# A change to a kernel

A Trainium2 kernel in raw Bass for eight cores. Each change is traced through the code before it is run; then its result is given, and at the end why.

## The reference

~~~python
import numpy as np
import jax
import jax.numpy as jnp
def _softmax(x, axis=-1):
    return jax.nn.softmax(x, axis=axis)
def _gelu(x):
    return jax.nn.gelu(x, approximate=True)
def _silu(x):
    return jax.nn.silu(x)
def _sigmoid(x):
    return jax.nn.sigmoid(x)
def _layernorm(x, axis=-1, eps=1e-05):
    m = jnp.mean(x, axis=axis, keepdims=True)
    v = jnp.var(x, axis=axis, keepdims=True)
    return (x - m) / jnp.sqrt(v + eps)
def _scatter_add(tgt, idx, src, axis=0):
    return tgt.at[idx].add(src)
def _segment_sum(src, seg, n):
    return jax.ops.segment_sum(src, seg, n)
kernel_name = 'mk_prb_d1_jaxref_r4_9d6eb3'
def setup_inputs(seed: int=0):
    np.random.seed(seed)
    _w = jnp.asarray
    def _L0_attn_setup():
        import jax, jax.numpy as jnp
        import numpy as np
        N_HEAD = 16
        MA_K = 0.02
        LEAKY_SLOPE = 0.02
        NEG_INF = -1000000000.0
        def _heads(t, H):
            B, T, C = t.shape
            return t.reshape(B, T, H, C // H).transpose(0, 2, 1, 3)
        key = jax.random.key(seed)
        k1, k2, k3, k4 = jax.random.split(key, 4)
        B, T, C = (2, 512, 256)
        x = jax.random.normal(k1, (B, T, C), dtype=jnp.float32)
        s = 1.0 / np.sqrt(C)
        W_attn = jax.random.normal(k2, (C, 2 * C), dtype=jnp.float32) * s
        W_k2 = jax.random.normal(k3, (C, C), dtype=jnp.float32) * s
        W_proj = jax.random.normal(k4, (C, C), dtype=jnp.float32) * s
        return {'x': x, 'W_attn': W_attn, 'W_k2': W_k2, 'W_proj': W_proj}
    _L0_attn_in = _L0_attn_setup()
    def _L0_ffn_setup():
        import jax, jax.numpy as jnp
        import numpy as np
        DIM = 256
        def _reference_tuple_inner(x, W_r, W_k, W_v, mu_r, mu_k):
            B, T, C = x.shape
            x_prev = jnp.concatenate([jnp.zeros((B, 1, C), x.dtype), x[:, :-1, :]], axis=1)
            xr = mu_r * x + (1.0 - mu_r) * x_prev
            xk = mu_k * x + (1.0 - mu_k) * x_prev
            r = jax.nn.sigmoid(jnp.einsum('btc,dc->btd', xr, W_r))
            k = jnp.einsum('btc,dc->btd', xk, W_k)
            k_act = jnp.square(jax.nn.relu(k))
            out = r * jnp.einsum('btc,dc->btd', k_act, W_v)
            new_state = x[:, -1, :]
            return (out, new_state)
        key = jax.random.key(seed)
        ks = jax.random.split(key, 6)
        B, T, C = (8, 512, DIM)
        x = jax.random.normal(ks[0], (B, T, C), dtype=jnp.float32)
        s = 1.0 / np.sqrt(C)
        W_r = jax.random.uniform(ks[1], (C, C), jnp.float32, -s, s)
        W_k = jax.random.uniform(ks[2], (C, C), jnp.float32, -s, s)
        W_v = jax.random.uniform(ks[3], (C, C), jnp.float32, -s, s)
        mu_r = jax.random.uniform(ks[4], (C,), jnp.float32)
        mu_k = jax.random.uniform(ks[5], (C,), jnp.float32)
        return {'x': x, 'W_r': W_r, 'W_k': W_k, 'W_v': W_v, 'mu_r': mu_r, 'mu_k': mu_k}
    _L0_ffn_in = _L0_ffn_setup()
    _d = {'L0_attn_x': _L0_attn_in['x'], 'L0_attn_W_attn': _L0_attn_in['W_attn'], 'L0_attn_W_k2': _L0_attn_in['W_k2'], 'L0_attn_W_proj': _L0_attn_in['W_proj'], 'L0_ffn_W_r': _L0_ffn_in['W_r'], 'L0_ffn_W_k': _L0_ffn_in['W_k'], 'L0_ffn_W_v': _L0_ffn_in['W_v'], 'L0_ffn_mu_r': _L0_ffn_in['mu_r'], 'L0_ffn_mu_k': _L0_ffn_in['mu_k']}
    _x0 = _d['L0_attn_x']
    _d['L0_attn_x'] = jax.random.normal(jax.random.fold_in(jax.random.key(seed), 1), (4, 2048, 256), dtype=_x0.dtype)
    del _x0
    return _d
def reference(L0_attn_x, L0_attn_W_attn, L0_attn_W_k2, L0_attn_W_proj, L0_ffn_W_r, L0_ffn_W_k, L0_ffn_W_v, L0_ffn_mu_r, L0_ffn_mu_k):
    def _L0_attn_ref(x, W_attn, W_k2, W_proj):
        import jax, jax.numpy as jnp
        import numpy as np
        N_HEAD = 16
        MA_K = 0.02
        LEAKY_SLOPE = 0.02
        NEG_INF = -1000000000.0
        def _heads(t, H):
            B, T, C = t.shape
            return t.reshape(B, T, H, C // H).transpose(0, 2, 1, 3)
        B, T, C = x.shape
        H = N_HEAD
        d = C // H
        scale = 1.0 / jnp.sqrt(jnp.asarray(d, x.dtype))
        qk = x @ W_attn
        q, k = jnp.split(qk, 2, axis=-1)
        q = _heads(q, H)
        k = _heads(k, H)
        v = _heads(x, H)
        scores = jnp.einsum('bhtd,bhsd->bhts', q, k) * scale
        causal = jnp.tril(jnp.ones((T, T), dtype=bool))
        scores = jnp.where(causal, scores, NEG_INF)
        attn = jax.nn.softmax(scores, axis=-1)
        y = jnp.einsum('bhts,bhsd->bhtd', attn, v)
        e = v[:, :, 1:, :] - y[:, :, :-1, :]
        k2 = _heads(x[:, :-1, :] @ W_k2, H)
        q2 = q[:, :, 1:, :]
        qa = -jax.nn.leaky_relu(-q2 * scale, negative_slope=LEAKY_SLOPE)
        ka = jax.nn.sigmoid(MA_K * (k2 * scale))
        w = jnp.einsum('bhtd,bhsd->bhts', qa, ka)
        w = jnp.tril(w)
        y2 = jnp.einsum('bhts,bhsd->bhtd', w, e)
        y2 = jnp.concatenate([jnp.zeros_like(y2[:, :, :1, :]), y2], axis=2)
        def merge(t):
            return t.transpose(0, 2, 1, 3).reshape(B, T, C)
        return merge(y) @ W_proj + merge(y2) @ W_proj
    def _L0_ffn_ref(x, W_r, W_k, W_v, mu_r, mu_k):
        import jax, jax.numpy as jnp
        import numpy as np
        DIM = 256
        def _reference_tuple_inner(x, W_r, W_k, W_v, mu_r, mu_k):
            B, T, C = x.shape
            x_prev = jnp.concatenate([jnp.zeros((B, 1, C), x.dtype), x[:, :-1, :]], axis=1)
            xr = mu_r * x + (1.0 - mu_r) * x_prev
            xk = mu_k * x + (1.0 - mu_k) * x_prev
            r = jax.nn.sigmoid(jnp.einsum('btc,dc->btd', xr, W_r))
            k = jnp.einsum('btc,dc->btd', xk, W_k)
            k_act = jnp.square(jax.nn.relu(k))
            out = r * jnp.einsum('btc,dc->btd', k_act, W_v)
            new_state = x[:, -1, :]
            return (out, new_state)
        return _reference_tuple_inner(x, W_r, W_k, W_v, mu_r, mu_k)[0]
    x = L0_attn_x
    xn = _layernorm(x, axis=-1)
    x = x + _L0_attn_ref(xn, L0_attn_W_attn, L0_attn_W_k2, L0_attn_W_proj) + _L0_ffn_ref(xn, L0_ffn_W_r, L0_ffn_W_k, L0_ffn_W_v, L0_ffn_mu_r, L0_ffn_mu_k)
    return x
_drawn_inputs = setup_inputs
def setup_inputs(seed=0):
    import zlib
    import numpy as np
    out = dict(_drawn_inputs(seed))
    spreads = {}
    factors = {'L0_attn_W_k2': 64.0,
     'L0_ffn_W_r': 8.0,
     'L0_ffn_W_k': 8.0,
     'L0_ffn_W_v': 8.0,
     'L0_ffn_mu_r': 8.0,
     'L0_ffn_mu_k': 8.0,
     'L0_attn_W_attn': 8.0,
     'L0_attn_W_proj': 6.532}
    for name, (base, spread) in spreads.items():
        noise = np.random.default_rng([zlib.crc32(name.encode()), seed]).standard_normal(out[name].shape)
        drawn = base * np.exp(spread * noise) if base else spread * noise
        out[name] = jnp.asarray(drawn.astype(out[name].dtype))
    for name, factor in factors.items():
        out[name] = (out[name] * factor).astype(out[name].dtype)
    return out
~~~

## The kernel

This version passes the check below. Parts that the changes do not touch are left out, as marked.

~~~python
import concourse.bass as bass
from concourse import mybir
from contextlib import ExitStack
FP32 = mybir.dt.float32
BF16 = mybir.dt.bfloat16
FP16 = mybir.dt.float16
INT32 = mybir.dt.int32
ALU = mybir.AluOpType
ACT = mybir.ActivationFunctionType
AX = mybir.AxisListType
CORES = 8
BATCHES = 4
SHARERS = CORES // BATCHES
T, C = 2048, 256
H = 16
D = C // H
P = 128
CB = C // P
CH = 512
TPC = CH // P
CPB = T // CH
TPB = T // P
OWN = T // SHARERS
BEFORE = T - OWN
OWN_CHUNK = BEFORE // CH
OWN_CHUNKS = CPB - OWN_CHUNK
QH = 4
NQ = H // QH
PAD = 32
VW = D + 1
SCALE = 1.0 / float(D) ** 0.5
MA_K, SLOPE, EPS = 0.02, 0.02, 1e-5
MASKED = -1.0e30
MROWS = 2 * D
MBLOCKS = P // MROWS
HALVES = 2
Q_HALVES = (0, 0, 1)
K_HALVES = (0, 1, 0)
SHARE = 2
HROWS = P // SHARE
SH = D * len(Q_HALVES)
HIDE_ROW = SH + HALVES
HIDE_FROM = HROWS // 2
HP = H // SHARE
# ... lines 45 to 49 left out
SLOTS = 3
START = 16
class Scratch:
    def __init__(self, nc):
# ... lines 54 to 56 left out
        self.q = dram("q_scratch", [HALVES, C, T], FP16)
        self.k = dram("k_scratch", [HALVES, C, T], FP16)
        self.ka = dram("ka_scratch", [BEFORE, C], FP32)
        self.res = dram("res_scratch", [OWN, C], FP32)
        self.y = dram("y_scratch", [NQ, P, BEFORE], FP32)
class OwnInputs:
    def __init__(self, nc, ctx):
        def sb(name, shape):
            return ctx.enter_context(nc.sbuf_tensor(name, shape, FP32))
        self.qa = sb("qa", [P, CB, OWN])
        self.kat = [sb(f"kat{i}", [P, CB, OWN]) for i in range(2)]
        self.ka = sb("ka_own", [P, OWN // P, C])
        self.vnext = sb("vnext", [P, OWN // P, C])
        self.yraw = sb("yraw", [P, NQ, OWN])
        self.parity = sb("parity", [P, 2])
        self.parity_made = ctx.enter_context(nc.semaphore("parity_made"))
        self.vnext_loaded = ctx.enter_context(nc.semaphore("vnext_loaded"))
# ... lines 74 to 80 stand in the diff
        def sb(name, shape, dt=FP32):
            return ctx.enter_context(nc.sbuf_tensor(name, shape, dt))
        def sem(name):
            return ctx.enter_context(nc.semaphore(name))
        self.q = sb("qst0", [P, HP, CH], FP16)
        self.k = sb("kst0", [P, HP, CH], FP16)
        self.halfscale = sb("halfscale", [P, 2])
        self.expscale = sb("expscale", [P, 1])
        self.ident = sb("a_ident", [P, P], FP16)
        self.pick = [sb(f"pick{i}", [P, P], FP16) for i in range(2)]
        self.pick_lower = sb("pick_lower", [P, P], FP16)
        self.mask_kq = sb("mask_kq", [P, HROWS], FP16)
        self.mask_upper = sb("mask_upper", [P, HROWS], FP16)
# ... lines 94 to 100 left out
        self.pmax = [sb(f"pmax{i}", [P, QH * TPC, CPB]) for i in range(2)]
# ... lines 102 to 104 left out
        self.sums = [sb(f"sums{i}", [P, CH], BF16) for i in range(SLOTS)]
        self.q_loaded, self.k_loaded = sem("q_loaded0"), sem("k_loaded0")
        self.steps = {name: sem(name) for name in self.STEPS}
        self.hidden_loaded = sem("hidden_loaded")
        self.scaled = sem("scaled")
        self.consts = sem("a_consts")
        self.filled = sem("filled")
        self.k_cleared, self.q_cleared = sem("k_cleared0"), sem("q_cleared0")
# ... lines 113 to 120 left out
def load_halves(sp, dst, halves, src, c, loaded):
    for e in range(SHARE):
        for i, part in enumerate(halves):
            row = HROWS * e + D * i
            rows = src[part, :, CH * c:CH * (c + 1)].rearrange("(a e d) t -> e d a t", e=SHARE, d=D)
            sp.dma_start(dst[row:row + D, :, :], rows[e]).then_inc(loaded, 16)
def project_stage(nc, ap, scr, val, first, mix, ctx_stores):
    with ExitStack() as ctx:
        def sb(name, shape, dt=FP32):
            return ctx.enter_context(nc.sbuf_tensor(name, shape, dt))
        def sem(name):
            return ctx.enter_context(nc.semaphore(name))
# ... lines 133 to 159 left out
        part = sb("part", [P, 4, HALVES, CH], FP16)
# ... lines 161 to 168 left out
        x_loaded = [sem(f"x_loaded{c}") for c in range(CPB)]
        w_attn_loaded = sem("w_attn_loaded")
        w_k2_loaded = sem("w_k2_loaded")
        w_ffn_loaded = sem("w_ffn_loaded")
        mu_loaded = sem("mu_loaded")
        consts = sem("p_consts")
        zeroed = sem("p_zeroed")
        wt_done = sem("wt_done")
        wt_copied = sem("wt_copied")
        started = []
        def step_sem(name):
            started.append(sem(name))
# ... lines 181 to 220 left out
        gate = sem("p_gate")
# ... lines 222 to 230 left out
        with nc.Block() as block:
            @block.vector
            def _(dve):
# ... lines 234 to 241 left out
                def deviation(g):
                    some, base = groups[g], START + g * CHAIN
                    dve.wait_ge(mv_done, START + some.stop)
                    nc.vector.tensor_scalar(var[:, some], mv[:, some, 1], EPS, None, ALU.add).then_inc(chain, 1)
# ... lines 246 to 248 left out
                    nc.vector.tensor_tensor(t1[:, some], inv[:, some], inv[:, some], ALU.mult).then_inc(chain, 1)
                    dve.wait_ge(chain, base + 3)
                    nc.vector.tensor_tensor(t2[:, some], t1[:, some], var[:, some], ALU.mult).then_inc(chain, 1)
                    dve.wait_ge(chain, base + 4)
                    nc.vector.tensor_scalar(t1[:, some], t2[:, some], -0.5, 1.5, ALU.mult, ALU.add).then_inc(chain, 1)
                    dve.wait_ge(chain, base + 5)
                    nc.vector.tensor_tensor(rstd[:, some], t1[:, some], inv[:, some], ALU.mult).then_inc(chain, 1)
                    nc.vector.tensor_copy(mean[:, some], mv[:, some, 0]).then_inc(chain, 1)
                    dve.wait_ge(chain, base + CHAIN)
                def normalise(c):
# ... lines 259 to 261 left out
                    for j in range(TPC):
                        i = TPC * c + j
                        nc.vector.tensor_scalar(xn[c % 2][:, j, :], x_all[:, i, :], mean[:, i:i + 1], rstd[:, i:i + 1],
                                                ALU.subtract, ALU.mult).then_inc(xn_done, 1)
                def half_scales():
# ... lines 267 to 272 left out
                    scale, bits = first.halfscale, first.halfscale[:, :].bitcast(INT32)
# ... lines 274 to 298 left out
                def shift(c):
# ... lines 300 to 310 left out
                    for use, dst in ((1, xk), (0, diff)):
                        if use == 0:
                            dve.wait_ge(mixed, START + f * 4 + CB)
                        for k in range(CB):
                            nc.vector.scalar_tensor_tensor(
                                out=dst[:, k, :], in0=diff[:, k, :], scalar=mu[:, use, k:k + 1],
                                in1=cur[:, k, 0:CH], op0=ALU.mult, op1=ALU.add).then_inc(mixed, 1)
                def halves(c):
                    f = c - OWN_CHUNK
                    for m in range(4):
# ... lines 321 to 327 left out
                        if f >= 0 and m < CB:
                            qan = mix.qa[:, m, CH * f:CH * (f + 1)]
                            nc.vector.scalar_tensor_tensor(out=qan, in0=bank[2 + m][:, :], scalar=-SCALE,
                                                           in1=qan, op0=ALU.mult, op1=ALU.max).then_inc(qan_done, 1)
                def odd_heads(f):
                    dve.wait_ge(mix.parity_made, mix.PARITY_STEPS)
                    for m in range(CB):
                        dve.wait_ge(katz_done[0], START + f * CB + m + 1)
                        nc.vector.tensor_scalar(mix.kat[1][:, m, CH * f:CH * (f + 1)], bank[6 + m][:, :],
                                                mix.parity[:, 1:2], None, ALU.mult).then_inc(katz_done[1], 1)
                def residual(c):
                    f = c - OWN_CHUNK
                    dve.wait_ge(res_stored, START + f * 16)
                    for u in range(2):
# ... lines 342 to 346 left out
                        nc.vector.tensor_tensor(out, bank[4 + u][:, :], gated, ALU.mult).then_inc(rv_done, 1)
                    for u in range(2):
# ... lines 349 to 351 left out
                        nc.vector.tensor_tensor(res[:, tiles, :], res[:, tiles, :], x_in, ALU.add).then_inc(res_done, 1)
# ... lines 353 to 372 left out
            def _(pe):
# ... lines 374 to 378 left out
                def turn_weights(i, dst):
                    for k in range(CB):
                        for m in range(CB):
                            at = C * k + P * m
# ... lines 383 to 472 left out
            def _(act):
# ... lines 474 to 484 left out
                def halves(c):
                    f = c - OWN_CHUNK
                    act.wait_ge(part_stored, START + c * 64)
                    for m in range(4):
                        act.wait_ge(qk_done, START + c * 4 + m + 1)
                        nc.scalar.activation(part[:, m, 0, :], bank[2 + m][:, :], ACT.Copy,
                                             scale=first.halfscale[:, m // CB:m // CB + 1]).then_inc(hi_done, 1)
                        if f >= 0 and m < CB:
                            nc.scalar.activation(mix.qa[:, m, CH * f:CH * (f + 1)], bank[2 + m][:, :], ACT.Copy,
                                                 scale=-SCALE * SLOPE).then_inc(slope_done, 1)
# ... lines 495 to 510 left out
                def own(c):
                    f = c - OWN_CHUNK
                    act.wait_ge(v_done, START + f * 2)
                    for m in range(CB):
                        act.wait_ge(kt_done, START + f * CB + m + 1)
                        nc.scalar.activation(kact[:, m, :], bank[m][:, :], ACT.Relu).then_inc(relu_done, 1)
# ... lines 517 to 525 left out
                    for m in range(CB):
                        act.wait_ge(kat_done, START + f * CB + m + 1)
                        nc.scalar.activation(mix.kat[0][:, m, CH * f:CH * (f + 1)], bank[6 + m][:, :], ACT.Copy,
                                             scale=mix.parity[:, 0:1]).then_inc(katz_done[0], 1)
# ... lines 530 to 559 left out
            def _(pool):
# ... lines 561 to 613 left out
                def make_fill():
# ... lines 615 to 637 left out
                    for pair, column in pairs:
                        nc.gpsimd.tensor_copy(pair[:, :], column[:, :].to_broadcast([P, 2])).then_inc(first.filled, 1)
                make_constants()
                for c in range(CPB):
                    pool.wait_ge(consts, 4)
                    pool.wait_ge(xn_done, START + c * TPC + TPC)
# ... lines 644 to 654 left out
            def _(sp):
                def rows(dram, c):
# ... lines 657 to 668 left out
                for c in range(CPB):
# ... lines 670 to 672 left out
                    sp.wait_ge(xn_done, START + c * TPC + TPC)
                    sp.dma_start(rows(scr.xn, c), xn[c % 2][:, :, :]).then_inc(xn_stored[c % 2], 16)
# ... lines 675 to 677 left out
                    for m in range(4):
                        sp.wait_ge(low_done, START + c * 4 + m + 1)
                        dst = scr.q if m < CB else scr.k
# ... lines 681 to 683 left out
                    if f < 0:
                        sp.wait_ge(ka_done, START + c * 2 + 2)
                        sp.dma_start(rows(scr.ka, c), ka[c][:, :, :]).then_inc(ka_stored, 16)
# ... lines 687 to 692 left out
                    if f >= 0:
# ... lines 694 to 697 left out
                        sp.dma_start(rows(scr.res, f), res[:, :, :]).then_inc(res_stored, 16)
class EarlierInputs:
    TILES = 2
    LOADED = 16 * 3
    def __init__(self, nc, ctx, scr, b):
        def sb(name, shape):
            return ctx.enter_context(nc.sbuf_tensor(f"{name}{b}", shape, FP32))
# ... lines 705 to 709 left out
    def load(self, sp, tile):
        scr, t0, W = self.scr, P * tile, self.TILES * P
        def rows(dram, row):
            return dram[row:row + W, :].rearrange("(i p) c -> p i c", p=P)
        sp.dma_start(self.yraw[:, :, :], scr.y[:, :, t0:t0 + W].rearrange("q p t -> p q t")).then_inc(self.loaded, 16)
        sp.dma_start(self.vnext[:, :, :], rows(scr.xn, t0 + 1)).then_inc(self.loaded, 16)
        sp.dma_start(self.ka[:, :, :], rows(scr.ka, t0)).then_inc(self.loaded, 16)
class MixStart:
    def __init__(self, nc, ctx):
        def sb(name, shape):
            return ctx.enter_context(nc.sbuf_tensor(name, shape, FP32))
# ... lines 721 to 728 left out
        self.steps = {name: ctx.enter_context(nc.semaphore(name)) for name in self.STEPS}
# ... lines 730 to 734 left out
    def make(self, nc, pool, hidden):
# ... lines 736 to 739 left out
        nc.gpsimd.tensor_scalar(self.seen[:, :], hidden[:, :], -1.0, 1.0, ALU.mult, ALU.add).then_inc(self.consts, 1)
# ... lines 741 to 745 left out
        rows = own[:, :].rearrange("p (g h) -> p g h", g=CB)
# ... lines 747 to 757 left out
def attention_stage(nc, ap, scr, val, first, start, mix, w_proj, w_loaded):
    BUFS = 2
    PROBS = 3
    LOADS = SHARE * len(Q_HALVES)
    PAIR = QH // SHARE
    LOWEST = -3.0e38
    cells = [(c, n) for c in range(CPB) for n in range(NQ)]
    NG = len(cells)
    blocks = [(g, j) for g, (c, _) in enumerate(cells) for j in range(TPC * (c + 1))]
# ... lines 767 to 769 left out
    NEGATE = 3
    def cut(c, j):
        return max(0, P * (j - TPC * c))
    def units(g):
        c, _ = cells[g]
# ... lines 775 to 777 left out
            if i == 0:
                return []
            return [(i, h, c, 0)] + ([(0, h, c, P * (i + 1))] if i == 2 else [])
        found = []
        for i in range(TPC):
            for pair in range(PAIR):
                heads = range(SHARE * pair, SHARE * (pair + 1))
                found += [[(i, h, seg, 0)] for seg in range(c) for h in heads]
# ... lines 786 to 791 stand in the diff
        todo = units(g)
        if g:
            todo.insert(BEFORE_TURN, ("turn", g - 1))
        peaks += todo
    peaks.append(("turn", NG - 1))
# ... lines 797 to 802 stand in the diff
        return slice(HROWS * (h % SHARE), HROWS * (h % SHARE + 1))
    def width(g, i, seg):
        return P * (i + 1) if seg == cells[g][0] else CH
    AFTER_TURN = 9
    EARLY = 3
    LEAD = 0.3
    MASK_COLUMNS = 128
    def work(c, j):
        return CH - cut(c, j) + (MASK_COLUMNS if j >= TPC * c else 0)
    def order():
        ready = [min(turn_of[g] + 1 + AFTER_TURN, len(peaks)) for g in range(NG)] + [len(peaks)]
        goal = list(ready)
        for g in range(1, NG - 1):
            c, n = cells[g]
            goal[g] += int(LEAD * n / NQ * (ready[g + 1] - ready[g])) if c + 1 < CPB else 0
# ... lines 818 to 831 left out
    steps = []
    for b, todo, before in order():
        g, j = blocks[b]
        steps += [("peak", w, 0) for w in todo[:before]]
        for x in range(3):
# ... lines 837 to 841 left out
            steps += [("peak", w, 0) for w in todo[before:before + share]]
# ... lines 843 to 848 left out
                steps.append(("early_add", tile - 1, 0))
    steps.append(("product", len(blocks) - 1, 0))
    with ExitStack() as ctx:
        def sb(name, shape, dt=FP32):
            return ctx.enter_context(nc.sbuf_tensor(name, shape, dt))
        def sem(name):
            return ctx.enter_context(nc.semaphore(name))
        qst = [first.q] + [sb(f"qst{i}", [P, HP, CH], FP16) for i in range(1, BUFS)]
# ... lines 857 to 862 stand in the diff
        added = [sb(f"added{i}", [P, C]) for i in range(2)]
        pmax, nmax, npart, mrow, sums = first.pmax, first.nmax, first.npart, first.mrow, first.sums
        ident, mask_qk = first.ident, first.mask_qk
        score = [ctx.enter_context(nc.psum_tensor(f"score{i}", [P, 2, CH], FP32)) for i in range(2)]
        acc = ctx.enter_context(nc.psum_tensor("acc", [P, CH], FP32))
        slot = [ctx.enter_context(nc.psum_tensor(f"slot{i}", [P, CH], FP32)) for i in range(SLOTS)]
        k_cleared = [first.k_cleared] + [sem(f"k_cleared{c}") for c in range(1, CPB)]
        q_cleared = [first.q_cleared] + [sem(f"q_cleared{c}") for c in range(1, CPB)]
        q_loaded = [first.q_loaded] + [sem(f"q_loaded{c}") for c in range(1, CPB)]
        k_loaded = [first.k_loaded] + [sem(f"k_loaded{c}") for c in range(1, CPB)]
        m_loaded = [sem(f"m_loaded{g}") for g in range(NG)]
        yt, y_stored = start.yt, start.y_stored
# ... lines 875 to 880 stand in the diff
        pv_done = steps_of["pv_done"]
        acc_copied = steps_of["acc_copied"]
        early_turned = steps_of["early_turned"]
        early_den_done = steps_of["early_den_done"]
        early_y_done = steps_of["early_y_done"]
        early_e_done = steps_of["early_e_done"]
        early_added = steps_of["early_added"]
        early_kept = steps_of["early_kept"]
        early_summed = steps_of["early_summed"]
        gate = sem("a_gate")
        acc_cleared = sem("acc_cleared")
        table_there = sem("table_there")
# ... lines 893 to 895 left out
            return earlier[b], use, i
        with nc.Block() as block:
            @block.sync
            def _(sp):
                def load(c):
                    sp.wait_ge(k_cleared[c], 1)
                    load_halves(sp, kst[c], K_HALVES, scr.k, c, k_loaded[c])
                    sp.wait_ge(q_cleared[c], 1 if c < BUFS else SHARE)
# ... lines 904 to 910 stand in the diff
                            sp.dma_start(qst[c % BUFS][row:row + 1, head:head + PAIR, :
                                                       ].rearrange("o a (i t) -> o (a i) t", t=P),
                                         mrow[g % 2][COLS // SHARE * e:COLS // SHARE * (e + 1), i, :]
                                         ).then_inc(m_loaded[g], 16)
                for g, (c, n) in enumerate(cells):
                    rows(g)
                    if g == 1:
                        first.wait_stores(sp)
                        load(1)
                    if g == NQ * OWN_CHUNK + 2:
                        for i in range(2):
                            sp.wait_ge(y_stored[i], 16 * NQ * OWN_CHUNK // 2)
# ... lines 923 to 926 left out
                sp.dma_start(mix.vnext[:, :, :], scr.xn[BEFORE + 1:T + 1, :].rearrange("(i p) c -> p i c", p=P)
                             ).then_inc(mix.vnext_loaded, 16)
                sp.dma_start(w_proj[:, :, :], ap["w_proj"].rearrange("(k p) n -> p k n", p=P)).then_inc(w_loaded, 16)
                for s in start.steps.values():
                    sp.sem_inc(s, START)
                for tile in range(EARLIER_BUFS * EarlierInputs.TILES, NE, EarlierInputs.TILES):
                    sp.wait_ge(early_added, START + tile - (EARLIER_BUFS - 1) * EarlierInputs.TILES)
# ... lines 934 to 956 stand in the diff
                        last = nc.tensor.transpose(dst[0:COLS, P * i:P * (i + 1)], npart[:, i, :], ident[:, :])
                    last.then_inc(peak_scored, 1)
                def scores(b, half):
                    g, j = blocks[b]
                    c, n = cells[g]
                    t0 = cut(c, j)
                    wd = CH - t0
                    diag = j >= TPC * c
                    if j == 0 and half == 0:
                        pe.wait_ge(m_loaded[g], ROWS_STORED)
                    pe.wait_ge(exp_done, START + 2 * b + half - 1)
                    for e in range(2):
                        h = 2 * half + e
                        keys = kst[j // TPC][rows_of(h), column(n, h), P * (j % TPC):P * (j % TPC + 1)]
                        last = nc.tensor.matmul(score[half][:, e, 0:wd], keys,
                                                qst[c % BUFS][rows_of(h), column(n, h), t0:CH],
                                                start=True, stop=not diag)
                    if diag:
                        for part in range(2):
                            for e in range(2):
                                rows, queries = rows_of(e), slice(HROWS * part, HROWS * (part + 1))
                                last = nc.tensor.matmul(score[half][:, e, queries], first.pick[part][rows, :],
                                                        first.mask_kq[rows, :], start=False, stop=(part == 1))
                    last.then_inc(scored, 1)
                def product(b):
                    g, j = blocks[b]
                    c, n = cells[g]
                    wd = CH - cut(c, j)
                    pe.wait_ge(exp_done, START + 2 * b + 2)
                    if b == 0:
                        pe.wait_ge(acc_cleared, 1)
                    if j == 0:
                        pe.wait_ge(acc_copied, START + g)
                    for h in range(QH):
                        p = prob[(2 * b + h // 2) % (2 * PROBS)]
                        last = nc.tensor.matmul(acc[PAD * h:PAD * h + VW, cut(c, j):CH],
                                                val[:, j, VW * (QH * n + h):VW * (QH * n + h + 1)],
                                                p[:, h % 2, 0:wd], start=(j == 0), stop=(j == TPC * (c + 1) - 1))
                    last.then_inc(pv_done, 1)
# ... lines 996 to 1002 stand in the diff
                    for q in range(NQ):
                        last = nc.tensor.transpose(slot[j % 2][:, P * q:P * (q + 1)],
                                                   x.yraw[:, q, P * i:P * (i + 1)], start.ident[:, :])
                    last.then_inc(early_turned, 1)
                def early_add(j):
                    x, use, i = earlier_of(j)
                    pe.wait_ge(early_e_done, START + j + 1)
                    pe.wait_ge(early_kept, START + j)
                    for k in range(CB):
                        last = nc.tensor.matmul(slot[2][:, P * k:P * (k + 1)], x.ka[:, i, P * k:P * (k + 1)],
                                                early_e[j % 2][:, P * k:P * (k + 1)], start=True, stop=True)
                    last.then_inc(early_added, 1)
                for kind, which, half in steps:
                    if kind == "peak":
                        turn(which) if peaks[which][0] == "turn" else peak(which)
                    elif kind == "scores":
# ... lines 1019 to 1026 left out
            def _(pool):
                first.wait_stores(pool)
                nc.gpsimd.memset(as_pairs(qst[1][:, :, :]), 0.0).then_inc(q_cleared[1], 1)
                def hide(c, e):
                    assert c + BUFS >= OWN_CHUNK
                    pool.wait_ge(pv_done, START + first_block[NQ * (c + 1)])
                    pool.wait_ge(q_cleared[1], 1)
                    if c:
                        pool.wait_ge(q_cleared[c + BUFS - 1], SHARE)
                    if e:
                        pool.wait_ge(q_cleared[c + BUFS], e)
                    rows = slice(HROWS * e + HIDE_FROM, HROWS * (e + 1))
                    nc.gpsimd.tensor_copy(as_pairs(qst[c % BUFS][rows, :, :]),
                                          first.hide_pair[rows, :].bitcast(FP32).to_broadcast(
                                              [HROWS // 2, HP * CH // 2])).then_inc(q_cleared[c + BUFS], 1)
# ... lines 1042 to 1049 left out
                for g, (c, n) in enumerate(cells):
# ... lines 1051 to 1053 left out
                    if c < OWN_CHUNK:
                        pool.wait_ge(acc_copied, START + g + 1)
# ... lines 1056 to 1061 left out
            def _(act):
                def copy_sums(g):
                    act.wait_ge(pv_done, START + first_block[g + 1])
                    c, n = cells[g]
                    if c < OWN_CHUNK:
                        act.wait_ge(y_stored[g % 2], g // 2 * 16)
                        dst = yt[g % 2][:, :]
                    else:
                        dst = mix.yraw[:, n, CH * (c - OWN_CHUNK):CH * (c - OWN_CHUNK + 1)]
                    nc.scalar.activation(dst, acc[:, :], ACT.Copy).then_inc(acc_copied, 1)
                first.wait_stores(act)
                nc.scalar.activation(yt[1][:, 0:1], first.hidden[:, :], ACT.Exp, scale=0.0).then_inc(table_there, 1)
                by = act.alloc_register("by_expscale")
                act.wait_ge(first.scaled, 1)
                act.reg_load(by, first.expscale[0:1, 0:1].bitcast(INT32))
                for c in range(1, CPB):
# ... lines 1078 to 1092 stand in the diff
                def reduce(w):
                    _, g, unit = peaks[w]
                    if w == first_unit[g] and g >= 2:
                        dve.wait_ge(nmax_done, START + (g - 1) * NEGATE)
                    dve.wait_ge(peak_scored, START + w + 1)
                    for i, h, seg, at in unit:
# ... lines 1099 to 1105 stand in the diff
                                                                  scale=1.0, scalar=LOWEST, op0=ALU.add, op1=ALU.max,
                                                                  accum_out=dst)
# ... lines 1108 to 1115 stand in the diff
                                            negate=True).then_inc(nmax_done, 1)
                    dve.wait_ge(nmax_done, START + g * NEGATE + 1)
                    nc.vector.tensor_scalar(npart[:, 0, :], nmax[:, :], 1.0 / HALF_BOUND, None, ALU.mult
                                            ).then_inc(nmax_done, 1)
                    dve.wait_ge(nmax_done, START + g * NEGATE + 2)
                    nc.vector.scalar_tensor_tensor(out=npart[:, 1, :], in0=nmax[:, :], scalar=1.0 / HALF_BOUND,
                                                   in1=npart[:, 0, :], op0=ALU.mult, op1=ALU.subtract
                                                   ).then_inc(nmax_done, 1)
                def keep_rows(w):
                    g = peaks[w][1]
                    dve.wait_ge(peak_scored, START + w + 1)
                    if g >= 2:
                        dve.wait_ge(m_loaded[g - 2], ROWS_STORED)
                    nc.vector.tensor_copy(mrow[g % 2][:, :, :].rearrange("p s t -> p (s t)"),
                                          slot[w % SLOTS][:, :].bitcast(FP16)[0:COLS, 0:HALVES * P]
                                          ).then_inc(peak_read, 1)
                def early_attention(j):
                    sums_of = slot[j % 2][:, :].rearrange("p (h w) -> p h w", w=PAD)
                    dve.wait_ge(early_turned, START + j + 1)
# ... lines 1135 to 1137 left out
                    nc.vector.tensor_tensor(early_y[j % 2][:, :, :], sums_of[:, :, 0:D],
                                            early_den[j % 2][:, :].unsqueeze(2).to_broadcast([P, H, D]),
                                            ALU.mult).then_inc(early_y_done, 1)
                def early_keep(j):
# ... lines 1142 to 1144 left out
                    dst = added[j % 2] if j else start.state
                    nc.vector.tensor_tensor(dst[:, :].rearrange("p (h d) -> p h d", d=D),
                                            slot[2][:, 0:C].rearrange("p (h d) -> p h d", d=D),
                                            start.own_before[:, :].unsqueeze(2).to_broadcast([P, H, D]),
                                            ALU.mult).then_inc(early_kept, 1)
                    if j:
                        dve.wait_ge(early_kept, START + j + 1)
                        dve.wait_ge(early_summed, START + j - 1)
                        nc.vector.tensor_tensor(start.state[:, :], start.state[:, :], added[j % 2][:, :],
# ... lines 1154 to 1159 stand in the diff
                        reduce(w)
                        if w == last_unit[peaks[w][1]]:
                            negate(peaks[w][1])
                for j in range(NE):
                    early_attention(j)
                    if j:
                        early_keep(j - 1)
                early_keep(NE - 1)
def mix_stage(nc, ap, scr, start, mix, w_proj, w_loaded):
    NT = OWN // P
    OUTS = 4
    GH = P // D
# ... lines 1172 to 1174 left out
    with ExitStack() as ctx:
        def sb(name, shape, dt=FP32):
            return ctx.enter_context(nc.sbuf_tensor(name, shape, dt))
        def sem(name):
            return ctx.enter_context(nc.semaphore(name))
# ... lines 1180 to 1192 left out
        ybank = ctx.enter_context(nc.psum_tensor("ybank", [P, CH], FP32))
# ... lines 1194 to 1196 left out
        e_cleared = sem("e_cleared")
        steps = start.steps
# ... lines 1199 to 1217 left out
        stored = [sem(f"m_stored{i}") for i in range(OUTS)]
        res_loaded = sem("res_loaded")
        with nc.Block() as block:
            @block.sync
            def _(sp):
# ... lines 1223 to 1226 left out
            def _(pe):
                def span(k):
                    return slice(P * k, P * (k + 1))
                def turn(k):
# ... lines 1231 to 1234 left out
                def inner(k):
                    pe.wait_ge(am_done, START + k * NQ)
                    for h in sorted(range(H), key=lambda h: place(h)[::-1]):
                        a, i = place(h)
                        rows, g = slice(MROWS * a, MROWS * (a + 1)), h // GH
# ... lines 1240 to 1251 left out
                def apply(k):
                    pe.wait_ge(y2t_done, START + k)
                    pe.wait_ge(e_done, START + k + 1)
                    pe.wait_ge(am_done, START + k * NQ + NQ)
# ... lines 1256 to 1310 left out
            def _(pool):
# ... lines 1312 to 1321 left out
                def keep(k):
                    pool.wait_ge(i_done, START + k + 1)
                    pool.wait_ge(snew_done, START + k + 1)
                    nc.gpsimd.tensor_tensor(state[:, :], state[:, :], snew[k % 2][:, :],
                                            ALU.add).then_inc(state_done, 1)
# ... lines 1327 to 1331 left out
            def _(act):
# ... lines 1333 to 1355 left out
            def _(dve):
                def attention(k):
                    dve.wait_ge(yt_done, START + k + 1)
                    sums = ybank[:, :].rearrange("p (h w) -> p h w", w=PAD)
                    nc.vector.reciprocal(den[k % 2][:, :], sums[:, :, D]).then_inc(den_done, 1)
# ... lines 1361 to 1363 left out
                    nc.vector.tensor_tensor(y[k % 2][:, :, :], sums[:, :, 0:D],
                                            den[k % 2][:, :].unsqueeze(2).to_broadcast([P, H, D]),
                                            ALU.mult).then_inc(y_done, 1)
                def masks(k, some):
                    dve.wait_ge(o_done, START + k - 1)
                    for a in some:
                        dve.wait_ge(a_done, START + k * NQ + a + 1)
                        nc.vector.tensor_tensor(am[k % 2][:, a, :, :], abank[a][:, :, :],
                                                strict[:, :].unsqueeze(1).to_broadcast([P, QH, P]),
                                                ALU.mult).then_inc(am_done, 1)
                def carried(k):
# ... lines 1375 to 1377 left out
                    nc.vector.tensor_tensor(yi[k % 2][:, :, :], kbank[:, 0:C].rearrange("p (h d) -> p h d", d=D),
                                            y[k % 2][:, :, :], ALU.add).then_inc(yi_done, 1)
                def total(k):
# ... lines 1381 to 1383 left out
                    nc.vector.tensor_tensor(ysum[k % 2][:, :, :],
                                            zbank[:, :].rearrange("p (h w) -> p h w", w=PAD)[:, :, 0:D],
                                            yi[k % 2][:, :, :], ALU.add).then_inc(ysum_done, 1)
                def own_blocks(k):
                    dve.wait_ge(s_done, START + k + 1)
                    dve.wait_ge(state_done, START + k - 1)
                    nc.vector.tensor_tensor(snew[k % 2][:, :].rearrange("p (h d) -> p h d", d=D),
                                            kbank[:, C:2 * C].rearrange("p (h d) -> p h d", d=D),
                                            own[:, :].unsqueeze(2).to_broadcast([P, H, D]),
                                            ALU.mult).then_inc(snew_done, 1)
                def finish(k):
# ... lines 1395 to 1398 left out
                    nc.vector.tensor_tensor(outt[k % OUTS][:, :], ybank[:, 0:C], res[:, k, :],
                                            ALU.add).then_inc(out_done, 1)
# ... lines 1401 to 1430 left out
def kernel(L0_attn_x, L0_attn_W_attn, L0_attn_W_k2, L0_attn_W_proj, L0_ffn_W_r, L0_ffn_W_k, L0_ffn_W_v,
# ... lines 1432 to 1438 left out
    for core in range(CORES):
        batch, share = divmod(core, SHARERS)
        rows = OWN * (share + 1)
# ... lines 1442 to 1452 left out
~~~

## The check

Each version is built for the chip and then run in the instruction-level simulator with its race detector on. The run must end, and the outputs must be finite and agree with the reference within bounds. A version can fail by a data race, a semaphore race, a deadlock, NaN or inf, wrong values, a read of memory that it has not written, or a refusal by the build. The simulator fills memory that was never written with NaN and refuses most reads of bytes that still belong to an earlier tile.

## Change 1, to the kernel above

~~~diff
--- before.py
+++ after.py
@@ -74,7 +74,7 @@
     PARITY_STEPS = 1 + MBLOCKS + 1
 class FirstChunk:
     STEPS = (
-        "peak_scored", "peak_read", "nmax_done", "scored", "exp_done", "pv_done", "acc_copied", "early_turned",
+        "peak_scored", "peak_read", "peak_copied", "nmax_done", "scored", "exp_done", "pv_done", "acc_copied", "early_turned",
         "early_den_done", "early_y_done", "early_e_done", "early_added", "early_kept", "early_summed")
     MASK_STEPS = 7 + 2 + 5 + 2 + 1 + 5 + 4
     def __init__(self, nc, ctx):
@@ -786,6 +786,16 @@
                 found += [diagonal(i, h) for h in heads if diagonal(i, h)]
         assert sum(len(unit) for unit in found) == TPC * QH * (c + 1)
         return [("unit", g, unit) for unit in found]
+    COPIED_HEAD = 0
+    def turn_or(w):
+        return peaks[w][0] == "turn"
+    def half_of(w):
+        if turn_or(w) or len(peaks[w][2]) > 1:
+            return None
+        _, g, ((i, h, seg, _),) = peaks[w]
+        if cells[g][0] < 2 or h != COPIED_HEAD or seg > 1:
+            return None
+        return ("copied", "merged")[seg]
     BEFORE_TURN = 3
     peaks = []
     for g in range(NG):
@@ -797,6 +807,15 @@
     last_unit = {item[1]: w for w, item in enumerate(peaks) if item[0] == "unit"}
     first_unit = {item[1]: w for w, item in reversed(list(enumerate(peaks))) if item[0] == "unit"}
     turn_of = {item[1]: w for w, item in enumerate(peaks) if item[0] == "turn"}
+    copied = [half_of(w) == "copied" for w in range(len(peaks))]
+    merged = [half_of(w) == "merged" for w in range(len(peaks))]
+    COPIES = 2
+    def copies_upto(w):
+        return sum(copied[:w + 1])
+    def reads_upto(w):
+        return w + 1 - sum(copied[:w + 1])
+    def merges_of(k):
+        return [w for w in range(len(peaks)) if merged[w]][k]
     def column(n, h):
         return PAIR * n + h // SHARE
     def rows_of(h):
@@ -857,6 +876,9 @@
         kst = [first.k] + [sb(f"kst{c}", [P, HP, CH], FP16) for c in range(1, CPB)]
         prob = [sb(f"prob{i}", [P, 2, CH]) for i in range(2 * PROBS)]
         earlier = [EarlierInputs(nc, ctx, scr, b) for b in range(EARLIER_BUFS)]
+        half = [sb(f"half{i}", [P, CH]) for i in range(COPIES)]
+        qneg = sb("qneg", [HROWS, NQ, CH], FP16)
+        qneg_done = sem("qneg_done")
         early_den = [sb(f"early_den{i}", [P, H]) for i in range(2)]
         early_y = [sb(f"early_y{i}", [P, H, D]) for i in range(2)]
         early_e = [sb(f"early_e{i}", [P, C]) for i in range(2)]
@@ -875,6 +897,7 @@
         steps_of = first.steps
         peak_scored = steps_of["peak_scored"]
         peak_read = steps_of["peak_read"]
+        peak_copied = steps_of["peak_copied"]
         nmax_done = steps_of["nmax_done"]
         scored = steps_of["scored"]
         exp_done = steps_of["exp_done"]
@@ -904,7 +927,7 @@
                     load_halves(sp, qst[c % BUFS], Q_HALVES, scr.q, c, q_loaded[c])
                 def rows(g):
                     c, n = cells[g]
-                    sp.wait_ge(peak_read, START + turn_of[g] + 1)
+                    sp.wait_ge(peak_read, START + reads_upto(turn_of[g]))
                     for e in range(SHARE):
                         for i in range(HALVES):
                             row, head = HROWS * e + SH + i, PAIR * n
@@ -934,23 +957,36 @@
                     earlier_of(tile)[0].load(sp, tile)
             @block.tensor
             def _(pe):
+                def slot_free(w):
+                    if w < SLOTS:
+                        return
+                    if copied[w - SLOTS]:
+                        pe.wait_ge(peak_copied, START + copies_upto(w - SLOTS))
+                    else:
+                        pe.wait_ge(peak_read, START + reads_upto(w - SLOTS))
                 def peak(w):
                     _, g, unit = peaks[w]
                     c, n = cells[g]
                     if w == first_unit[g] and n == 0:
                         pe.wait_ge(q_loaded[c], 16 * LOADS)
                         pe.wait_ge(k_loaded[c], 16 * LOADS)
-                    pe.wait_ge(peak_read, START + w - SLOTS + 1)
+                    slot_free(w)
+                    if copied[w] and n == 0:
+                        pe.wait_ge(qneg_done, c - 1)
                     for i, h, seg, at in unit:
                         wd = width(g, i, seg)
                         last = nc.tensor.matmul(slot[w % SLOTS][:, at:at + wd],
                                                 qst[c % BUFS][rows_of(h), column(n, h), P * i:P * (i + 1)],
-                                                kst[seg][rows_of(h), column(n, h), 0:wd], start=True, stop=True)
+                                                kst[seg][rows_of(h), column(n, h), 0:wd], start=True,
+                                                stop=not copied[w])
+                        if copied[w]:
+                            last = nc.tensor.matmul(slot[w % SLOTS][:, :], qneg[:, n, P * i:P * (i + 1)],
+                                                    kst[1][rows_of(h), column(n, h), :], start=False, stop=True)
                     last.then_inc(peak_scored, 1)
                 def turn(w):
                     g = peaks[w][1]
                     dst = slot[w % SLOTS][:, :].bitcast(FP16)
-                    pe.wait_ge(peak_read, START + w - SLOTS + 1)
+                    slot_free(w)
                     pe.wait_ge(nmax_done, START + (g + 1) * NEGATE)
                     pe.sem_inc(gate, 1)
                     for i in range(HALVES):
@@ -996,7 +1032,8 @@
                 def early_turn(j):
                     x, use, i = earlier_of(j)
                     if j == 0:
-                        pe.wait_ge(peak_read, START + len(peaks))
+                        pe.wait_ge(peak_read, START + reads_upto(len(peaks) - 1))
+                        pe.wait_ge(peak_copied, START + copies_upto(len(peaks) - 1))
                         pe.wait_ge(start.consts, MixStart.MADE)
                     pe.wait_ge(x.loaded, EarlierInputs.LOADED * (use + 1))
                     pe.wait_ge(early_y_done, START + j - 1)
@@ -1078,15 +1115,28 @@
                     nc.scalar.activation(as_pairs(kst[c][:, :, :]),
                                          first.fill_keys(c).to_broadcast([P, HP * CH // 2]), ACT.Copy
                                          ).then_inc(k_cleared[c], 1)
-                for b, (g, j) in enumerate(blocks):
-                    wd = CH - cut(cells[g][0], j)
-                    act.wait_ge(pv_done, START + b - PROBS + 1)
-                    for half in range(2):
-                        act.wait_ge(scored, START + 2 * b + half + 1)
-                        nc.scalar.activation(prob[(2 * b + half) % (2 * PROBS)][:, :, 0:wd], score[half][:, :, 0:wd],
-                                             ACT.Exp, scale=by).then_inc(exp_done, 1)
-                    if g and j == 0:
-                        copy_sums(g - 1)
+                def exponentials(b, half):
+                    wd = CH - cut(cells[blocks[b][0]][0], blocks[b][1])
+                    if half == 0:
+                        act.wait_ge(pv_done, START + b - PROBS + 1)
+                    act.wait_ge(scored, START + 2 * b + half + 1)
+                    nc.scalar.activation(prob[(2 * b + half) % (2 * PROBS)][:, :, 0:wd], score[half][:, :, 0:wd],
+                                         ACT.Exp, scale=by).then_inc(exp_done, 1)
+                def copy_half(w):
+                    k = copies_upto(w) - 1
+                    if k >= COPIES:
+                        act.wait_ge(peak_read, START + reads_upto(merges_of(k - COPIES)))
+                    act.wait_ge(peak_scored, START + w + 1)
+                    nc.scalar.activation(half[k % COPIES][:, :], slot[w % SLOTS][:, :], ACT.Relu
+                                         ).then_inc(peak_copied, 1)
+                for kind, which, part in steps:
+                    if kind == "scores":
+                        exponentials(which, part)
+                        g, j = blocks[which]
+                        if g and j == 0 and part == 1:
+                            copy_sums(g - 1)
+                    elif kind == "peak" and copied[which]:
+                        copy_half(which)
                 copy_sums(NG - 1)
             @block.vector
             def _(dve):
@@ -1099,7 +1149,13 @@
                         wd = width(g, i, seg)
                         column_of = TPC * (PAIR * (h % SHARE) + h // SHARE) + i
                         src, dst = slot[w % SLOTS][:, at:at + wd], pmax[g % 2][:, column_of, seg:seg + 1]
-                        if seg == cells[g][0]:
+                        if merged[w]:
+                            k = sum(merged[:w])
+                            dve.wait_ge(peak_copied, START + k + 1)
+                            last = nc.vector.tensor_tensor_reduce(out=sums[w % SLOTS][:, at:at + wd], in0=src,
+                                                                  in1=half[k % COPIES][:, :], scale=1.0, scalar=LOWEST,
+                                                                  op0=ALU.add, op1=ALU.max, accum_out=dst)
+                        elif seg == cells[g][0]:
                             dve.sem_inc(gate, 1)
                             last = nc.vector.tensor_tensor_reduce(out=sums[w % SLOTS][:, at:at + wd], in0=src,
                                                                   in1=mask_qk[:, CH - wd:CH],
@@ -1108,8 +1164,12 @@
                         else:
                             last = nc.vector.tensor_reduce(dst, src, AX.X, ALU.max)
                     last.then_inc(peak_read, 1)
+                def negate_queries(c):
+                    dve.wait_ge(q_loaded[c], 16 * LOADS)
+                    rows = qst[c % BUFS][rows_of(COPIED_HEAD), :, :].rearrange("p (n a) t -> p n a t", a=PAIR)
+                    nc.vector.tensor_scalar(qneg[:, :, :], rows[:, :, 0, :], -1.0, None, ALU.mult).then_inc(qneg_done, 1)
                 def negate(g):
-                    dve.wait_ge(peak_read, START + last_unit[g] + 1)
+                    dve.wait_ge(peak_read, START + reads_upto(last_unit[g]))
                     if g:
                         dve.wait_ge(peak_scored, START + turn_of[g - 1] + 1)
                     nc.vector.tensor_reduce(nmax[:, :], pmax[g % 2][:, :, 0:cells[g][0] + 1], AX.X, ALU.max,
@@ -1154,6 +1214,11 @@
                                                 ALU.add).then_inc(early_summed, 1)
                 nc.vector.memset(acc[:, :], 0.0).then_inc(acc_cleared, 1)
                 for w in range(len(peaks)):
+                    g = peaks[w][1]
+                    if w == first_unit[g] and cells[g][0] >= 2 and cells[g][1] == 0:
+                        negate_queries(cells[g][0])
+                    if copied[w]:
+                        continue
                     if peaks[w][0] == "turn":
                         keep_rows(w)
                     else:
~~~

### Trace

1. The hunks in order.
 - `STEPS` gains `peak_copied`.
 - `COPIED_HEAD`, `half_of` mark single units of head 0, cells with c >= 2: seg 0 "copied", seg 1 "merged".
 - Lists `copied`, `merged` and the counters `copies_upto`, `reads_upto`, `merges_of` are added.
 - SBUF gains `half` (two [128, 512] fp32), `qneg` ([64, 4, 512] fp16) and the semaphore `qneg_done`.
 - SP `rows` waits on `reads_upto`.
 - PE: `slot_free` replaces the `peak_read` wait in `peak` and `turn`; copied units get a second accumulating matmul with `qneg` and `kst[1]`; `early_turn` waits on both counters.
 - ACT walks `steps`, with `copy_half` (Relu from a slot to `half`).
 - DVE: `reduce` gains the merged branch, `negate_queries` is new, `negate` waits on `reads_upto`, and the peak loop skips copied units.

2. Constants: QH = 4, NQ = 4, SHARE = 2, PAIR = 2, TPC = 4, SLOTS = 3, COPIES = 2, START = 16. Cells g = 8..15 have c = 2 or 3. For pair 0 and row tile i, units come from `for seg in range(c) for h in heads`: (seg 0, h 0), (seg 0, h 1), (seg 1, h 0), (seg 1, h 1), and so on. So if a copied unit sits at p, its merged partner sits at p+2. The turn of g-1 is inserted at index 3 of the cell, after the merged unit of i = 0. There are 4 pairs per cell and 32 in all.

3. Arithmetic. Slot p holds q·k0 + (−q)·k1; Relu gives max(s0−s1, 0); the merged unit adds s1, giving max(s0, s1). `qneg` comes from `rows[:, :, 0, :]`, column PAIR·n, which is `column(n, 0)`, on partitions 0 to 63, those of `rows_of(0)`. Both matmuls use the same 64 rows. The first has `start=True, stop=False`, the second `start=False, stop=True`, on the same whole slot. The Trainium skill's PSUM page says a matmul without `first_mm` adds where the bit is set, so the difference forms correctly.

4. Operand legality: ACT reads PSUM and writes fp32 SBUF. The merged `tensor_tensor_reduce` takes one PSUM input (`src`) and one SBUF input (`half`), as the VectorE limit of one PSUM tensor input asks. `qneg` is fp16 SBUF to SBUF. Growth is 4096 + 4096 = 8192 bytes per partition; the total cannot be formed from the printed lines.

5. Names: `half` as a list in the stage versus the PE loop `for kind, which, half in steps`. That loop makes `half` local to the PE function only, and PE's `peak` does not use the list. ACT uses `part` in its loop, and `copy_half` sees the outer list. No collision appears.

6. `qneg`: can the second `negate_queries` overwrite it while PE reads it? DVE runs it at the first unit of g = 12, after reducing g = 11's units with `dve.wait_ge(peak_scored, START + w + 1)`. PE matmuls complete in order, so every chunk 2 read is over. In the other direction, `pe.wait_ge(qneg_done, c - 1)` gives 1 for c = 2 and 2 for c = 3, and that semaphore starts at 0 and is incremented once per chunk. Closed.

7. Slot reuse. For w-3 copied, PE waits `peak_copied >= START + copies_upto(w-3)`; otherwise `peak_read >= START + reads_upto(w-3)`. With p copied, p+3 waits for the Relu of p. DVE increments `peak_read` once per non-copied item, matching `reads_upto`. These waits rest on `peak_copied` beginning at 16, like its sisters in `STEPS`; the lines that raise the step semaphores are left out. Were it to begin at 0, PE's wait for 17 would be met only after 17 copies, and no fourth unit after a first copied one could run.

8. `half` reuse by ACT: copy k >= 2 waits `peak_read` for merge k-2. For k = 2 that is merge 0, long before in PE's order. That protects the write after the read.

9. `half` read by DVE: does the merged branch wait for the copy? The line is `dve.wait_ge(peak_copied, k + 1)`, with `k = sum(merged[:w])`. Every other wait on this semaphore carries START. For k = 0 it asks for 1, while the semaphore already stands at 16. For k = 15 it asks for 16, still met before any copy. For k = 31 it asks for 32, which is reached after 16 copies. So the wait lags by 16 copies and never holds the read of copy k+1.

10. Could something else order it? DVE also waits `peak_scored >= START + w + 1` for w = p+2. PE reaches p+2 after `slot_free(p+2)`, which concerns p-1, not p. PE's peak p+3, the first to wait on the Relu of p, is later than the merged unit. `peak_scored` says that the matmul of p finished, not that ACT copied it. DVE's earlier work, unit p+1, has no link to ACT. In ACT's stream `copy_half(p)` can stand behind exponentials and `copy_sums`. So ACT's write of `half[0]` and DVE's read of it at g = 8 have no path between them.

11. For later k, could a lagging 16 or the slot waits cover it? For k = 2, the copy 0 into the same buffer is ordered before, but copy 2 is again unordered with its own merge. The fault repeats for each pair. On the first use, `half[0]` may even be unwritten, which would hold NaN.

12. A second fault: `negate` takes the max over `pmax[g % 2][:, :, 0:cells[g][0] + 1]`, while head 0's seg 0 column (columns 0 to 3) is no longer written for c >= 2. It was written by g = 6 or 7, so it holds a stale peak of other queries. Softmax tolerates a too large shift only until exp underflows; with score spread near 64, some rows could underflow to a zero sum. This shows in values, after the race.

13. Deadlock: ACT follows the same `steps` as PE, so `copy_half` stands where PE issues the peak. `copy_sums` waits for the product of an earlier block, and a cycle would need a slot reuse of a copied unit between those steps. The lines that place the products are left out, so no cycle is shown.

14. Weighing: the unordered access to `half` is met first, at the first merged unit of g = 8, on every schedule a race detector would consider. The stale `pmax` column comes later, in the values. An uninitialised read is a possible face of the same missing order. The forecast is a data race on `half` between ACT's Relu and DVE's merged reduce.

Verdict before the run: it fails with a data race (chance of passing: 3 in 100).

### Result

The version produced NaN or inf.

~~~text
NonfiniteError: den0 has 16 nonfinite elements, 0.048828125%
~~~

## Trying a fix

Step 12 found it: `den0`, likely mix_stage's `den[0]`, holds reciprocals of sums that stale peaks emptied; 16 elements are nonfinite, and 0.048828125% makes 32768 checked. Those columns must stop deciding; lowering them once, after cell 7's `negate`, covers both `pmax` buffers and all eight cells from 8.

~~~diff
--- before.py
+++ after.py
@@ -973,5 +973,5 @@
                     slot_free(w)
                     if copied[w] and n == 0:
-                        pe.wait_ge(qneg_done, c - 1)
+                        pe.wait_ge(qneg_done, c + 1)
                     for i, h, seg, at in unit:
                         wd = width(g, i, seg)
@@ -1166,4 +1166,9 @@
                     last.then_inc(peak_read, 1)
                 def negate_queries(c):
+                    if c == 2:
+                        dve.wait_ge(nmax_done, START + NQ * c * NEGATE)
+                        for buf in pmax:
+                            nc.vector.memset(buf[:, 0:TPC, 0:1], LOWEST).then_inc(qneg_done, 1)
+                        dve.wait_ge(qneg_done, 2)
                     dve.wait_ge(q_loaded[c], 16 * LOADS)
                     rows = qst[c % BUFS][rows_of(COPIED_HEAD), :, :].rearrange("p (n a) t -> p n a t", a=PAIR)
~~~

Head 0's columns 0 to 3 of segment 0 hold LOWEST from cell 8 on, so the merged maximum in segment 1 decides. The memsets follow cell 7's `negate` and precede every later read of `pmax`. `qneg_done` reaches 3 and then 4, which PE's `c + 1` asks for. The merged branch already waits for `START + k + 1` copies, so `half` is ordered. No space is added; a race that the nonfinite values hid remains the risk. Chance of passing: 86 in 100.

The patched version passed the check.

The pass confirms that the stale `pmax` entry caused the nonfinite values, and it shows no race behind that; the patched version was not run on a chip. The patch cures the fault and keeps the whole change. PE's first copied unit and the negation now stand behind two memsets that neither reads. The layout of `den0` was guessed at left-out lines.

## Why change 1 failed

A max must read only entries written for its own cell, or entries too low to decide it, such as `LOWEST` in the patch; the rule comes from the code. Before the change, `tensor_reduce(dst, src, AX.X, ALU.max)` rewrote head 0's seg 0 entries in each of the cells 8 to 15. Afterwards half of them even inherited the peak of another head, left by g = 6 or g = 7. A chip would be harmed too, since the stale value is plain arithmetic.

The trace in hindsight. Step 12 reached the cause, but closed "This shows in values, after the race", though its own zero sum goes into `nc.vector.reciprocal(den[k % 2][:, :], sums[:, :, D])`, which is printed and gives inf. Step 14 then ranked the race above it, visible "on every schedule", without support.

Steps 9 to 11 misread the merged branch. The diff prints `dve.wait_ge(peak_copied, START + k + 1)`, and step 9 quoted it without START. With the base of 16 that PE's `START + copies_upto` implies, this wait holds the merged read until copy k is complete, so the path that step 10 missed is there and nothing lags by 16 copies. The failing run reported no race, and the patched version keeps that line unchanged and passes. Step 11's unwritten NaN in `half` is not the cause either: the repair leaves `half` and its waits alone, and the failure goes.

To carry over. When a change merges two partial results and stops writing one entry of a reused table, check every later reduction that still reads the entry and what the previous cell left there. If the result is a softmax shift, follow an overlarge one through the zero sum to the reciprocal.
